# Graph-attention pre-layernorm kernel: how the per-side semaphore records are built

A Trainium2 kernel in raw Bass, reviewed for correctness before it was run.

## The reference

~~~python
import numpy as np
import jax
import jax.numpy as jnp
def _softmax(x, axis=-1):
    return jax.nn.softmax(x, axis=axis)
def _gelu(x):
    return jax.nn.gelu(x, approximate=True)
def _silu(x):
    return jax.nn.silu(x)
def _sigmoid(x):
    return jax.nn.sigmoid(x)
def _layernorm(x, axis=-1, eps=1e-05):
    m = jnp.mean(x, axis=axis, keepdims=True)
    v = jnp.var(x, axis=axis, keepdims=True)
    return (x - m) / jnp.sqrt(v + eps)
def _scatter_add(tgt, idx, src, axis=0):
    return tgt.at[idx].add(src)
def _segment_sum(src, seg, n):
    return jax.ops.segment_sum(src, seg, n)
kernel_name = 'mk_adj_preln_d1_adj_r2_cb8bfc'
def setup_inputs(seed: int=0):
    np.random.seed(seed)
    _w = jnp.asarray
    def _rec_inputs():
        import jax
        import jax.numpy as jnp
        _gk = jax.random.key(seed)
        x = -0.0002928 + 1 * jax.random.normal(jax.random.fold_in(_gk, 1), (4096, 256), jnp.float32)
        _a = jax.random.bernoulli(jax.random.fold_in(_gk, 2), 0.000976562, (4096, 4096))
        adj = _a.astype(jnp.int32)
        return (x, adj)
    x, adj = _rec_inputs()
    def _L0_gnn_setup():
        import jax, jax.numpy as jnp
        import numpy as np
        N_X, N_NEIGH, D_IN, D_HID, D_OUT = (4096, 4096, 256, 32, 128)
        NEG_BIG = -9000000000000000.0
        key = jax.random.key(seed)
        ks = jax.random.split(key, 16)
        s_in = 1.0 / np.sqrt(D_IN)
        s_hid = 1.0 / np.sqrt(D_HID)
        return {'x': jax.random.normal(ks[0], (N_X, D_IN), jnp.float32), 'neigh': jax.random.normal(ks[1], (N_NEIGH, D_IN), jnp.float32), 'adj': jax.random.randint(ks[2], (N_X, N_NEIGH), 0, 2, jnp.int32), 'Wx1': jax.random.uniform(ks[3], (D_IN, D_HID), jnp.float32, -s_in, s_in), 'bx1': jnp.zeros((D_HID,), jnp.float32), 'Wx2': jax.random.uniform(ks[4], (D_HID, D_HID), jnp.float32, -s_hid, s_hid), 'bx2': jnp.zeros((D_HID,), jnp.float32), 'Wn1': jax.random.uniform(ks[5], (D_IN, D_HID), jnp.float32, -s_in, s_in), 'bn1': jnp.zeros((D_HID,), jnp.float32), 'Wn2': jax.random.uniform(ks[6], (D_HID, D_HID), jnp.float32, -s_hid, s_hid), 'bn2': jnp.zeros((D_HID,), jnp.float32), 'Wv': jax.random.uniform(ks[7], (D_IN, D_OUT), jnp.float32, -s_in, s_in), 'bv': jnp.zeros((D_OUT,), jnp.float32), 'Wfx': jax.random.uniform(ks[8], (D_IN, D_OUT), jnp.float32, -s_in, s_in), 'bfx': jnp.zeros((D_OUT,), jnp.float32)}
    _L0_gnn_all = _L0_gnn_setup()
    _L0_gnn_in = {k: v for k, v in _L0_gnn_all.items() if k in ('neigh', 'Wx1', 'bx1', 'Wx2', 'bx2', 'Wn1', 'bn1', 'Wn2', 'bn2', 'Wv', 'bv', 'Wfx', 'bfx')}
    del _L0_gnn_all
    return {'x': x, 'adj': adj, 'L0_gnn_neigh': _L0_gnn_in['neigh'], 'L0_gnn_Wx1': _L0_gnn_in['Wx1'], 'L0_gnn_bx1': _L0_gnn_in['bx1'], 'L0_gnn_Wx2': _L0_gnn_in['Wx2'], 'L0_gnn_bx2': _L0_gnn_in['bx2'], 'L0_gnn_Wn1': _L0_gnn_in['Wn1'], 'L0_gnn_bn1': _L0_gnn_in['bn1'], 'L0_gnn_Wn2': _L0_gnn_in['Wn2'], 'L0_gnn_bn2': _L0_gnn_in['bn2'], 'L0_gnn_Wv': _L0_gnn_in['Wv'], 'L0_gnn_bv': _L0_gnn_in['bv'], 'L0_gnn_Wfx': _L0_gnn_in['Wfx'], 'L0_gnn_bfx': _L0_gnn_in['bfx']}
def reference(x, adj, L0_gnn_neigh, L0_gnn_Wx1, L0_gnn_bx1, L0_gnn_Wx2, L0_gnn_bx2, L0_gnn_Wn1, L0_gnn_bn1, L0_gnn_Wn2, L0_gnn_bn2, L0_gnn_Wv, L0_gnn_bv, L0_gnn_Wfx, L0_gnn_bfx):
    import jax
    import jax.numpy as jnp
    def _L0_gnn_ref(x, neigh, adj, Wx1, bx1, Wx2, bx2, Wn1, bn1, Wn2, bn2, Wv, bv, Wfx, bfx):
        import jax, jax.numpy as jnp
        import numpy as np
        N_X, N_NEIGH, D_IN, D_HID, D_OUT = (4096, 4096, 256, 32, 128)
        NEG_BIG = -9000000000000000.0
        neib_att = jnp.tanh(neigh @ Wn1 + bn1) @ Wn2 + bn2
        value = neigh @ Wv + bv
        x_att = jnp.tanh(x @ Wx1 + bx1) @ Wx2 + bx2
        ws = jnp.einsum('nh,mh->nm', x_att, neib_att)
        ws = jax.nn.leaky_relu(ws, negative_slope=0.01)
        ws = jnp.where(adj > 0, ws, jnp.float32(NEG_BIG))
        ws = jax.nn.softmax(ws, axis=1)
        agg_neib = ws @ value
        out = jnp.concatenate([x @ Wfx + bfx, agg_neib], axis=1)
        return out
    h = jnp.maximum(_layernorm(x, axis=-1), 0.0)
    x = x + _L0_gnn_ref(h, L0_gnn_neigh, adj, L0_gnn_Wx1, L0_gnn_bx1, L0_gnn_Wx2, L0_gnn_bx2, L0_gnn_Wn1, L0_gnn_bn1, L0_gnn_Wn2, L0_gnn_bn2, L0_gnn_Wv, L0_gnn_bv, L0_gnn_Wfx, L0_gnn_bfx)
    return x
_drawn_inputs = setup_inputs
def setup_inputs(seed=0):
    import zlib
    import numpy as np
    out = dict(_drawn_inputs(seed))
    spreads = {'L0_gnn_bx1': (0.0, 2.0),
     'L0_gnn_bx2': (0.0, 0.585),
     'L0_gnn_bn1': (0.0, 2.0),
     'L0_gnn_bn2': (0.0, 2.0),
     'L0_gnn_bv': (0.0, 0.1),
     'L0_gnn_bfx': (0.0, 0.1)}
    factors = {'L0_gnn_Wx1': 8.0, 'L0_gnn_Wx2': 8.0, 'L0_gnn_Wn1': 8.0, 'L0_gnn_Wn2': 8.0}
    for name, (base, spread) in spreads.items():
        noise = np.random.default_rng([zlib.crc32(name.encode()), seed]).standard_normal(out[name].shape)
        drawn = base * np.exp(spread * noise) if base else spread * noise
        out[name] = jnp.asarray(drawn.astype(out[name].dtype))
    for name, factor in factors.items():
        out[name] = (out[name] * factor).astype(out[name].dtype)
    return out
~~~

## The kernel before

This version passed the check below.

~~~python
import concourse.bass as bass
from concourse import mybir
from contextlib import ExitStack
from types import SimpleNamespace
def preln_gnn(nc, x, adj, neigh, Wx1, bx1, Wx2, bx2, Wn1, bn1, Wn2, bn2, Wv, bv, Wfx, bfx, out):
    f32, bf16, i32 = mybir.dt.float32, mybir.dt.bfloat16, mybir.dt.int32
    ALU = mybir.AluOpType
    ACT = mybir.ActivationFunctionType
    AX = mybir.AxisListType
    P = 128
    N, D = x.shape
    M = neigh.shape[0]
    H = Wx1.shape[1]
    DO = Wv.shape[1]
    KD = D // P
    R = 4
    G = N // (P * R)
    GW = P * R
    TW = DO + H
    MC = M // P
    Q = M // 512
    BIG = float(2 ** 100)
    EPS = 1e-5
    assert N == M
    x_v = x.rearrange("(g p r) d -> g p r d", p=P, r=R)
    n_v = neigh.rearrange("(g p r) d -> g p r d", p=P, r=R)
    adj_v = adj.rearrange("(g p r) m -> g p r m", p=P, r=R)
    out_v = out.rearrange("(g p r) d -> g p r d", p=P, r=R)
    ctx = ExitStack()
    with ctx:
        def sb(name, shape, dt=f32):
            return ctx.enter_context(nc.sbuf_tensor(name, shape, dt))
        def sem(name):
            return ctx.enter_context(nc.semaphore(name))
        table = nc.dram_tensor("table", (M, TW), f32).ap()
        tab_w = table.rearrange("(g p r) d -> g p r d", p=P, r=R)
        tab_r = table.rearrange("(c p) d -> p c d", p=P)
        ident = sb("ident", [P, P])
        identb = sb("identb", [P, P], bf16)
        halfneg = sb("halfneg", [P, R])
        w1 = {s: sb(f"w1{s}", [P, KD, H]) for s in "nx"}
        w2 = {s: sb(f"w2{s}", [H, H]) for s in "nx"}
        ww = {s: sb(f"ww{s}", [P, KD, DO]) for s in "nx"}
        b1 = {s: sb(f"b1{s}", [H, 1]) for s in "nx"}
        b2x = sb("b2x", [H, 1])
        b2n = sb("b2n", [P, H])
        bvb = sb("bvb", [P, DO])
        bfb = sb("bfb", [P, DO])
        rows = [sb(f"rows{b}", [P, R, D]) for b in range(2)]
        hgrp = sb("hgrp", [P, R, D])
        rowsT = sb("rowsT", [P, KD, GW])
        tanhT = sb("tanhT", [H, GW])
        tab = [sb(f"tab{b}", [P, R, TW]) for b in range(2)]
        left = [sb(f"left{b}", [P, R, DO]) for b in range(2)]
        xbias = sb("xbias", [P, R, DO])
        stats = sb("stats", [P, R, 6])
        meanvar = sb("meanvar", [P, R, 2])
        vareps = sb("vareps", [P, R])
        rstd = sb("rstd", [P, R])
        shift = sb("shift", [P, R])
        xaT = sb("xaT", [H, N])
        adjt = [sb(f"adjt{b}", [P, M], i32) for b in range(2)]
        masked = sb("masked", [P, M], bf16)
        V = sb("V", [P, MC, DO])
        na = sb("na", [P, MC, H])
        naT = sb("naT", [H, M])
        xag = sb("xag", [H, GW])
        negpart = [sb(f"negpart{k}", [P, 512]) for k in range(2)]
        L = [sb(f"L{b}", [P, M]) for b in range(2)]
        cmax = sb("cmax", [P, Q])
        rmax = sb("rmax", [P, 1])
        nmax = sb("nmax", [P, 1])
        rsum = sb("rsum", [P, 1])
        rinv = sb("rinv", [P, 1])
        PT = [sb(f"PT{k}", [P, 512]) for k in range(2)]
        xres = sb("xres", [P, R, DO])
        right = [sb(f"right{b}", [P, R, DO]) for b in range(2)]
        bank = [ctx.enter_context(nc.psum_tensor(f"bank{k}", [P, 512], f32)) for k in range(8)]
        weights_loaded = sem("weights_loaded")
        zeroed = sem("zeroed")
        ident_ready = sem("ident_ready")
        consts_ready = sem("consts_ready")
        def side(s):
            return SimpleNamespace(
                name=s,
                rows_loaded=[sem(f"rows_loaded_{s}{b}") for b in range(2)],
                T0_copied=sem(f"T0_copied_{s}"), T1_copied=sem(f"T1_copied_{s}"),
                transposed=sem(f"transposed_{s}"), hidden=sem(f"hidden_{s}"), tanh_ready=sem(f"tanh_ready_{s}"),
                wide=sem(f"wide_{s}"), second=sem(f"second_{s}"), wide_copied=sem(f"wide_copied_{s}"),
                second_copied=sem(f"second_copied_{s}"), stored=[sem(f"stored_{s}{b}") for b in range(2)],
            )
        nb, xs = side("n"), side("x")
        stats_ready = sem("stats_ready")
        var_ready = sem("var_ready")
        vareps_ready = sem("vareps_ready")
        rstd_ready = sem("rstd_ready")
        shift_ready = sem("shift_ready")
        h_ready = sem("h_ready")
        xbias_ready = sem("xbias_ready")
        d_table = sem("d_table")
        d_naT = sem("d_naT")
        d_naT_copied = sem("d_naT_copied")
        d_adj = [sem(f"d_adj{b}") for b in range(2)]
        d_mask = sem("d_mask")
        d_xag = sem("d_xag")
        d_score = sem("d_score")
        d_neg = sem("d_neg")
        d_leaky = sem("d_leaky")
        d_rmax = sem("d_rmax")
        d_nmax = sem("d_nmax")
        d_exp = sem("d_exp")
        d_xpose = sem("d_xpose")
        d_pt = [sem(f"d_pt{k}") for k in range(2)]
        d_agg = sem("d_agg")
        d_rinv = sem("d_rinv")
        d_xres = sem("d_xres")
        d_right = sem("d_right")
        d_stored = sem("d_stored")
        pe_gate, dve_gate, pool_gate = sem("pe_gate"), sem("dve_gate"), sem("pool_gate")
        psT = [bank[0], bank[1]]
        psH = bank[2]
        psW = [bank[3], bank[4]]
        psS = [bank[5], bank[6]]
        NW = 14
        block = ctx.enter_context(nc.Block())
        @block.sync
        def _(sp):
            def load(dst, src):
                sp.dma_start(dst, src).then_inc(weights_loaded, 16)
            sp.dma_start(rows[0][:], n_v[0]).then_inc(nb.rows_loaded[0], 16)
            for s, a, b_, c, d_, e in (("n", Wn1, Wn2, Wv, bn1, None), ("x", Wx1, Wx2, Wfx, bx1, None)):
                load(w1[s][:], a.rearrange("(k p) h -> p k h", p=P))
                load(w2[s][:], b_)
                load(ww[s][:], c.rearrange("(k p) h -> p k h", p=P))
                load(b1[s][:], d_.rearrange("(h a) -> h a", a=1))
            load(b2x[:], bx2.rearrange("(h a) -> h a", a=1))
            load(b2n[:], bn2.partition_broadcast(P))
            load(bvb[:], bv.partition_broadcast(P))
            load(bfb[:], bfx.partition_broadcast(P))
            sp.dma_start(rows[1][:], n_v[1]).then_inc(nb.rows_loaded[1], 16)
            with sp.Fori(0, G // 2 - 1) as it:
                for b in range(2):
                    sp.wait_ge(nb.transposed, 2 * (2 * it + b + 1))
                    sp.dma_start(rows[b][:], n_v[2 * it + 2 + b]).then_inc(nb.rows_loaded[b], 16)
            for b in range(2):
                sp.wait_ge(nb.transposed, 2 * (G - 1 + b))
                sp.dma_start(rows[b][:], x_v[b]).then_inc(xs.rows_loaded[b], 16)
            with sp.Fori(0, G // 2 - 1) as it:
                for b in range(2):
                    sp.wait_ge(h_ready, R * (2 * it + b + 1) + 1)
                    sp.wait_ge(xbias_ready, 2 * it + b + 1)
                    sp.dma_start(rows[b][:], x_v[2 * it + 2 + b]).then_inc(xs.rows_loaded[b], 16)
            for b in range(2):
                sp.wait_ge(nb.stored[b], 16 * (G // 2 + 1))
            sp.dma_start(V[:], tab_r[:, :, 0:DO]).then_inc(d_table, 16)
            sp.dma_start(na[:], tab_r[:, :, DO:TW]).then_inc(d_table, 16)
            for r in range(2):
                sp.dma_start(adjt[r][:], adj_v[0, :, r, :]).then_inc(d_adj[r], 16)
            def dense_loads(g, last):
                sp.wait_ge(d_right, R * g + 1)
                sp.dma_start(xres[:], x_v[g, :, :, DO:D]).then_inc(d_xres, 16)
                for r in range(2, R):
                    sp.wait_ge(d_mask, R * g + r - 1)
                    sp.dma_start(adjt[r % 2][:], adj_v[g, :, r, :]).then_inc(d_adj[r % 2], 16)
                for r in range(0 if last else 2):
                    sp.wait_ge(d_mask, R * g + r + 3)
                    sp.dma_start(adjt[r][:], adj_v[g + 1, :, r, :]).then_inc(d_adj[r], 16)
            with sp.Fori(0, G - 1) as g:
                dense_loads(g, False)
            dense_loads(G - 1, True)
        @block.gpsimd
        def _(pool):
            nc.gpsimd.memset(ident[:], 0.0).then_inc(zeroed, 1)
            nc.gpsimd.memset(identb[:], 0.0).then_inc(zeroed, 1)
            nc.gpsimd.memset(halfneg[:], -0.5).then_inc(consts_ready, 1)
            pool.wait_ge(zeroed, 2)
            for m in (ident, identb):
                nc.gpsimd.affine_select(out=m[:], in_=m[:], compare_op=ALU.not_equal, fill=1.0, base=0,
                                        pattern=[[-1, P]], channel_multiplier=1).then_inc(ident_ready, 1)
            pool.wait_ge(weights_loaded, 16 * 12)
            pool.wait_ge(consts_ready, 1)
            with pool.Fori(0, G // 2) as it:
                for b in range(2):
                    j = 2 * it + b
                    pool.wait_ge(xs.rows_loaded[b], 16 * (it + 1))
                    pool.wait_ge(xs.wide_copied, j + 1)
                    nc.gpsimd.tensor_tensor(xbias[:], rows[b][:, :, 0:DO],
                                            bfb[:].unsqueeze(1).to_broadcast([P, R, DO]),
                                            ALU.add).then_inc(xbias_ready, 1)
                    pool.wait_ge(var_ready, R * (j + 1))
                    pool.wait_ge(shift_ready, j + 1)
                    pool.sem_inc(pool_gate, 1)
                    nc.gpsimd.tensor_scalar(vareps[:], meanvar[:, :, 1], EPS, None, ALU.add).then_inc(vareps_ready, 1)
                    pool.wait_ge(vareps_ready, j + 1)
                    pool.wait_ge(h_ready, R * j + 1)
                    nc.gpsimd.tensor_tensor(rstd[:], vareps[:], halfneg[:], ALU.pow).then_inc(rstd_ready, 1)
        @block.tensor
        def _(pe):
            def transposes(sd, j, src):
                for k, copied in enumerate((sd.T0_copied, sd.T1_copied)):
                    pe.wait_ge(copied, j + 1)
                    for r in range(R):
                        last = nc.tensor.transpose(psT[k][:, r * P:(r + 1) * P], src[:, r, k * P:(k + 1) * P], ident[:])
                    last.then_inc(sd.transposed, 1)
            def hidden(sd, j):
                pe.wait_ge(sd.T0_copied, j + 2)
                pe.wait_ge(sd.T1_copied, j + 2)
                pe.wait_ge(sd.tanh_ready, j + 1)
                for k in range(KD):
                    last = nc.tensor.matmul(psH[0:H, :], w1[sd.name][:, k, :], rowsT[:, k, :],
                                            start=k == 0, stop=k == KD - 1)
                last.then_inc(sd.hidden, 1)
            def wide(sd, j, b):
                pe.wait_ge(sd.wide_copied, j + 1)
                for r in range(R):
                    for k in range(KD):
                        last = nc.tensor.matmul(psW[b][:, r * DO:(r + 1) * DO], rowsT[:, k, r * P:(r + 1) * P],
                                                ww[sd.name][:, k, :], start=k == 0, stop=k == KD - 1)
                last.then_inc(sd.wide, 1)
            pe.wait_ge(ident_ready, 2)
            pe.wait_ge(weights_loaded, 16 * 12)
            with pe.Fori(0, G // 2) as it:
                for b in range(2):
                    j = 2 * it + b
                    pe.wait_ge(nb.rows_loaded[b], 16 * (it + 1))
                    transposes(nb, j, rows[b])
                    hidden(nb, j)
                    wide(nb, j, b)
                    pe.wait_ge(nb.tanh_ready, j + 2)
                    pe.wait_ge(nb.second_copied, j + 1)
                    pe.sem_inc(pe_gate, 1)
                    for r in range(R):
                        last = nc.tensor.matmul(psS[b][:, r * H:(r + 1) * H], tanhT[:, r * P:(r + 1) * P], w2["n"][:],
                                                start=True, stop=True)
                    last.then_inc(nb.second, 1)
            pe.wait_ge(nb.wide_copied, G + 1)
            pe.wait_ge(nb.second_copied, G + 1)
            with pe.Fori(0, G // 2) as it:
                for b in range(2):
                    j = 2 * it + b
                    pe.wait_ge(h_ready, R * (j + 1) + 1)
                    transposes(xs, j, hgrp)
                    hidden(xs, j)
                    wide(xs, j, b)
                    pe.wait_ge(xs.tanh_ready, j + 2)
                    pe.wait_ge(xs.second_copied, j + 1)
                    pe.sem_inc(pe_gate, 1)
                    nc.tensor.matmul(psS[b][0:H, :], w2["x"][:], tanhT[:], start=True, stop=True).then_inc(xs.second, 1)
            pe.wait_ge(xs.wide_copied, G + 1)
            pe.wait_ge(xs.second_copied, G + 1)
            pe.wait_ge(d_table, 32)
            for q in range(Q):
                if q >= 2:
                    pe.wait_ge(d_naT_copied, q - 1)
                for c in range(4):
                    last = nc.tensor.transpose(bank[q % 2][0:H, c * P:(c + 1) * P], na[:, 4 * q + c, :], ident[:])
                last.then_inc(d_naT, 1)
            pe.wait_ge(d_naT_copied, Q)
            with pe.Fori(0, G) as g:
                pe.wait_ge(d_xag, g + 1)
                for r in range(R):
                    t = R * g + r
                    pe.wait_ge(d_mask, t + 1)
                    for q in range(Q):
                        pe.wait_ge(d_leaky, Q * t + q + 1)
                        nc.tensor.matmul(bank[q % 2][:], identb[:], masked[:, q * 512:(q + 1) * 512], start=True, stop=False)
                        nc.tensor.matmul(bank[q % 2][:], xag[:, r * P:(r + 1) * P], naT[:, q * 512:(q + 1) * 512],
                                         start=False, stop=True).then_inc(d_score, 1)
                    def weights_T(u):
                        pe.wait_ge(d_pt[u % 2], (Q // 2) * t + u // 2 + 1)
                        for c in range(4):
                            last = nc.tensor.transpose(bank[2 + u % 2][:, c * P:(c + 1) * P],
                                                       L[r % 2][:, (4 * u + c) * P:(4 * u + c + 1) * P], ident[:])
                        last.then_inc(d_xpose, 1)
                    pe.wait_ge(d_exp, t + 1)
                    pe.wait_ge(d_right, t + 1)
                    weights_T(0)
                    for u in range(Q):
                        if u + 1 < Q:
                            weights_T(u + 1)
                        pe.wait_ge(d_pt[u % 2], (Q // 2) * t + u // 2 + 2)
                        for c in range(4):
                            last = nc.tensor.matmul(bank[4][:, 0:DO], PT[u % 2][:, c * P:(c + 1) * P], V[:, 4 * u + c, :],
                                                    start=(u == 0 and c == 0), stop=(u == Q - 1 and c == 3))
                    last.then_inc(d_agg, 1)
        @block.scalar
        def _(act):
            for s in (nb.T0_copied, nb.tanh_ready, xs.T0_copied, xs.tanh_ready, xs.second_copied, h_ready):
                act.sem_inc(s, 1)
            act.wait_ge(weights_loaded, 16 * 12)
            for b in range(2):
                act.sem_inc(nb.stored[b], 16)
                act.sem_inc(xs.stored[b], 16)
            with act.Fori(0, G // 2) as it:
              for b in range(2):
                j = 2 * it + b
                act.wait_ge(nb.transposed, 2 * j + 1)
                nc.scalar.activation(rowsT[:, 0, :], psT[0][:], ACT.Copy).then_inc(nb.T0_copied, 1)
                act.wait_ge(nb.hidden, j + 1)
                nc.scalar.activation(tanhT[:], psH[0:H, :], ACT.Tanh, bias=b1["n"][:]).then_inc(nb.tanh_ready, 1)
                act.wait_ge(nb.wide, j + 1)
                act.wait_ge(nb.second, j + 1)
                act.wait_ge(nb.wide_copied, j + 2)
                act.wait_ge(nb.second_copied, j + 2)
                act.dma_start(tab_w[j], tab[b][:]).then_inc(nb.stored[b], 16)
            with act.Fori(0, G // 2) as it:
                for b in range(2):
                    j = 2 * it + b
                    act.wait_ge(shift_ready, j + 2)
                    for r in range(R):
                        nc.scalar.activation(hgrp[:, r, :], rows[b][:, r, :], ACT.Relu, scale=rstd[:, r:r + 1],
                                             bias=shift[:, r:r + 1]).then_inc(h_ready, 1)
                    act.wait_ge(xs.transposed, 2 * j + 1)
                    nc.scalar.activation(rowsT[:, 0, :], psT[0][:], ACT.Copy).then_inc(xs.T0_copied, 1)
                    act.wait_ge(xs.hidden, j + 1)
                    nc.scalar.activation(tanhT[:], psH[0:H, :], ACT.Tanh, bias=b1["x"][:]).then_inc(xs.tanh_ready, 1)
                    act.wait_ge(xs.second, j + 1)
                    nc.scalar.activation(xaT[:, bass.ds(j * GW, GW)], psS[b][0:H, :], ACT.Identity,
                                         bias=b2x[:]).then_inc(xs.second_copied, 1)
                    act.wait_ge(xs.wide_copied, j + 2)
                    act.dma_start(out_v[j, :, :, 0:DO], left[b][:]).then_inc(xs.stored[b], 16)
            for b in range(2):
                act.wait_ge(xs.stored[b], 16 * (G // 2 + 1))
            act.sem_inc(d_pt[0], 1)
            act.sem_inc(d_stored, 16)
            act.wait_ge(xs.second_copied, G + 1)
            with act.Fori(0, G) as g:
                nc.scalar.activation(xag[:], xaT[:, bass.ds(g * GW, GW)], ACT.Copy).then_inc(d_xag, 1)
                for r in range(R):
                    t = R * g + r
                    for q in range(Q):
                        act.wait_ge(d_score, Q * t + q + 1)
                        act.wait_ge(d_leaky, Q * t + q + 1)
                        nc.scalar.activation(negpart[q % 2][:], bank[q % 2][:], ACT.Relu, scale=-0.99).then_inc(d_neg, 1)
                    act.wait_ge(d_nmax, t + 1)
                    act.wait_ge(d_rinv, t + 1)
                    nc.scalar.activation(L[r % 2][:], L[r % 2][:], ACT.Exp, bias=nmax[:],
                                         accum_out=rsum[:]).then_inc(d_exp, 1)
                    for u in range(0, Q, 2):
                        act.wait_ge(d_xpose, Q * t + u + 1)
                        nc.scalar.activation(PT[0][:], bank[2][:], ACT.Copy).then_inc(d_pt[0], 1)
                act.wait_ge(d_right, R * (g + 1) + 1)
                act.dma_start(out_v[g, :, :, DO:D], right[0][:]).then_inc(d_stored, 16)
            act.wait_ge(d_stored, 16 * (G + 1))
        @block.vector
        def _(dve):
            for s in (nb.T1_copied, nb.wide_copied, nb.second_copied, xs.T1_copied, xs.wide_copied, shift_ready):
                dve.sem_inc(s, 1)
            dve.wait_ge(weights_loaded, 16 * 12)
            with dve.Fori(0, G // 2) as it:
                for b in range(2):
                    j = 2 * it + b
                    dve.wait_ge(nb.transposed, 2 * j + 2)
                    nc.vector.tensor_copy(rowsT[:, 1, :], psT[1][:]).then_inc(nb.T1_copied, 1)
                    dve.wait_ge(nb.wide, j + 1)
                    dve.wait_ge(nb.stored[b], 16 * (it + 1))
                    nc.vector.tensor_tensor(tab[b][:, :, 0:DO], psW[b][:].rearrange("p (r d) -> p r d", r=R),
                                            bvb[:].unsqueeze(1).to_broadcast([P, R, DO]), ALU.add).then_inc(nb.wide_copied, 1)
                    dve.wait_ge(nb.second, j + 1)
                    nc.vector.tensor_tensor(tab[b][:, :, DO:TW], psS[b][:, 0:R * H].rearrange("p (r d) -> p r d", r=R),
                                            b2n[:].unsqueeze(1).to_broadcast([P, R, H]), ALU.add).then_inc(nb.second_copied, 1)
            with dve.Fori(0, G // 2) as it:
                for b in range(2):
                    j = 2 * it + b
                    dve.wait_ge(xs.rows_loaded[b], 16 * (it + 1))
                    for r in range(R):
                        nc.vector.bn_stats(stats[:, r, :], rows[b][:, r, :]).then_inc(stats_ready, 1)
                    dve.wait_ge(stats_ready, R * (j + 1))
                    dve.sem_inc(dve_gate, 1)
                    for r in range(R):
                        nc.vector.bn_aggr(meanvar[:, r, :], stats[:, r, :]).then_inc(var_ready, 1)
                    dve.wait_ge(rstd_ready, j + 1)
                    dve.wait_ge(var_ready, R * (j + 1))
                    nc.vector.scalar_tensor_tensor(shift[:], meanvar[:, :, 0], -1.0, rstd[:], ALU.mult,
                                                   ALU.mult).then_inc(shift_ready, 1)
                    dve.wait_ge(xs.transposed, 2 * j + 2)
                    nc.vector.tensor_copy(rowsT[:, 1, :], psT[1][:]).then_inc(xs.T1_copied, 1)
                    dve.wait_ge(xs.wide, j + 1)
                    dve.wait_ge(xbias_ready, j + 1)
                    dve.wait_ge(xs.stored[b], 16 * (it + 1))
                    nc.vector.tensor_tensor(left[b][:], psW[b][:].rearrange("p (r d) -> p r d", r=R), xbias[:],
                                            ALU.add).then_inc(xs.wide_copied, 1)
            dve.sem_inc(d_leaky, 2)
            dve.sem_inc(d_pt[1], 1)
            dve.sem_inc(d_right, 1)
            dve.sem_inc(d_rinv, 1)
            for q in range(Q):
                dve.wait_ge(d_naT, q + 1)
                nc.vector.tensor_copy(naT[:, q * 512:(q + 1) * 512], bank[q % 2][0:H, :]).then_inc(d_naT_copied, 1)
            with dve.Fori(0, G) as g:
                for r in range(R):
                    t = R * g + r
                    dve.wait_ge(d_adj[r % 2], 32 * g + 16 * (r // 2) + 16)
                    nc.vector.tensor_scalar(masked[:], adjt[r % 2][:], 0.0, -BIG, ALU.is_le, ALU.mult).then_inc(d_mask, 1)
                    for q in range(Q):
                        dve.wait_ge(d_neg, Q * t + q + 1)
                        dve.sem_inc(dve_gate, 1)
                        nc.vector.tensor_tensor_reduce(out=L[r % 2][:, q * 512:(q + 1) * 512], in0=bank[q % 2][:],
                                                       in1=negpart[q % 2][:], scale=1.0, scalar=-3.0e38,
                                                       op0=ALU.add, op1=ALU.max,
                                                       accum_out=cmax[:, q:q + 1]).then_inc(d_leaky, 1)
                    dve.wait_ge(d_leaky, Q * (t + 1) + 2)
                    nc.vector.tensor_reduce(rmax[:], cmax[:], AX.X, ALU.max).then_inc(d_rmax, 1)
                    dve.wait_ge(d_rmax, t + 1)
                    nc.vector.tensor_scalar(nmax[:], rmax[:], -1.0, None, ALU.mult).then_inc(d_nmax, 1)
                    for u in range(1, Q, 2):
                        dve.wait_ge(d_xpose, Q * t + u + 1)
                        nc.vector.tensor_copy(PT[1][:], bank[3][:]).then_inc(d_pt[1], 1)
                    dve.wait_ge(d_exp, t + 1)
                    nc.vector.reciprocal(rinv[:], rsum[:]).then_inc(d_rinv, 1)
                    dve.wait_ge(d_agg, t + 1)
                    dve.wait_ge(d_rinv, t + 2)
                    if r == 0:
                        dve.wait_ge(d_xres, 16 * (g + 1))
                        dve.wait_ge(d_stored, 16 * (g + 1))
                    nc.vector.scalar_tensor_tensor(right[0][:, r, :], bank[4][:, 0:DO], rinv[:], xres[:, r, :],
                                                   ALU.mult, ALU.add).then_inc(d_right, 1)
_INS = ["x", "adj"] + ["L0_gnn_" + n for n in
        ("neigh", "Wx1", "bx1", "Wx2", "bx2", "Wn1", "bn1", "Wn2", "bn2", "Wv", "bv", "Wfx", "bfx")]
def kernel(**inputs):
    import numpy as np
    import concourse.bacc as bacc
    from concourse.bass_utils import run_bass_kernel_spmd
    nc = bacc.Bacc("TRN2", target_bir_lowering=False, num_devices=1)
    arrays, args = {}, []
    for name in _INS:
        a = np.ascontiguousarray(inputs[name])
        arrays[name] = a
        args.append(nc.dram_tensor(name, a.shape, mybir.dt.from_np(a.dtype), kind="ExternalInput").ap())
    args.append(nc.dram_tensor("out", arrays["x"].shape, mybir.dt.float32, kind="ExternalOutput").ap())
    preln_gnn(nc, *args)
    return run_bass_kernel_spmd(nc, [arrays], core_ids=[0]).results[0]["out"]
~~~

## The change

The kernel keeps one record of semaphores for the neighbour side and one for the x side, and passes them to shared helpers such as `transposes`, `hidden` and `wide`. This version builds each record with a small local class, `Side`, whose constructor assigns one attribute per semaphore, and drops the `SimpleNamespace` import. The engine programs, buffers and waits keep their text.

~~~diff
--- before.py
+++ after.py
@@ -1,8 +1,7 @@
 import concourse.bass as bass
 from concourse import mybir
 from contextlib import ExitStack
-from types import SimpleNamespace
 def preln_gnn(nc, x, adj, neigh, Wx1, bx1, Wx2, bx2, Wn1, bn1, Wn2, bn2, Wv, bv, Wfx, bfx, out):
     f32, bf16, i32 = mybir.dt.float32, mybir.dt.bfloat16, mybir.dt.int32
     ALU = mybir.AluOpType
     ACT = mybir.ActivationFunctionType
@@ -79,18 +78,23 @@
         weights_loaded = sem("weights_loaded")
         zeroed = sem("zeroed")
         ident_ready = sem("ident_ready")
         consts_ready = sem("consts_ready")
-        def side(s):
-            return SimpleNamespace(
-                name=s,
-                rows_loaded=[sem(f"rows_loaded_{s}{b}") for b in range(2)],
-                T0_copied=sem(f"T0_copied_{s}"), T1_copied=sem(f"T1_copied_{s}"),
-                transposed=sem(f"transposed_{s}"), hidden=sem(f"hidden_{s}"), tanh_ready=sem(f"tanh_ready_{s}"),
-                wide=sem(f"wide_{s}"), second=sem(f"second_{s}"), wide_copied=sem(f"wide_copied_{s}"),
-                second_copied=sem(f"second_copied_{s}"), stored=[sem(f"stored_{s}{b}") for b in range(2)],
-            )
-        nb, xs = side("n"), side("x")
+        class Side:
+            def __init__(self, s):
+                self.name = s
+                self.rows_loaded = [sem(f"rows_loaded_{s}{b}") for b in range(2)]
+                self.T0_copied = sem(f"T0_copied_{s}")
+                self.T1_copied = sem(f"T1_copied_{s}")
+                self.transposed = sem(f"transposed_{s}")
+                self.hidden = sem(f"hidden_{s}")
+                self.tanh_ready = sem(f"tanh_ready_{s}")
+                self.wide = sem(f"wide_{s}")
+                self.second = sem(f"second_{s}")
+                self.wide_copied = sem(f"wide_copied_{s}")
+                self.second_copied = sem(f"second_copied_{s}")
+                self.stored = [sem(f"stored_{s}{b}") for b in range(2)]
+        nb, xs = Side("n"), Side("x")
         stats_ready = sem("stats_ready")
         var_ready = sem("var_ready")
         vareps_ready = sem("vareps_ready")
         rstd_ready = sem("rstd_ready")
~~~

## The check

The check is the build for the chip, then a run in the instruction-level simulator with its race detector on. The run must end, and the outputs must be finite and agree with the reference within bounds. The ways it can end:

A. it passes
B. a data race: two accesses to the same memory (SBUF, PSUM or DRAM) that nothing orders, a PSUM bank conflict among them
C. a semaphore race: a wait that different increments can meet, or an increment or clear that is not ordered with a wait and can change what the wait sees
D. deadlock or hang: instructions wait on each other for ever, whether the build finds the cycle, the simulator stops, or the run times out
E. NaN or inf turns up in an output or on the way
F. wrong values: finite, but they differ from the reference by more than the check allows
G. a read of memory that was never written or still holds another tile's data, or an access out of bounds
H. the build refuses the kernel: no space, an operand or instruction that the hardware rules do not allow, or a check of the builder such as low-precision accumulation
I. the chip stops the program with an error

## The review, before the run

The diff touches only Python that runs while the kernel is built. The risk is therefore a lost, renamed, shared or reordered semaphore, or a Python scoping error. Any of these would reach the engines through `nb` and `xs`.

**Attributes.** The old record held `name`, `rows_loaded`, `T0_copied`, `T1_copied`, `transposed`, `hidden`, `tanh_ready`, `wide`, `second`, `wide_copied`, `second_copied` and `stored`. The constructor assigns the same twelve. Every use in the engine blocks (`sd.T0_copied`, `nb.stored[b]`, `xs.rows_loaded[b]`, `w1[sd.name]`) finds its attribute.

**Sharing between the two sides.** All assignments go through `self.` inside `__init__`; none sits in the class body. `Side("n")` and `Side("x")` therefore own separate semaphores. Class-level attributes would have merged counts such as `transposed`, but that is not what is written.

**Names and order.** Each f-string equals the old one, and the suffix `n` or `x` keeps names unique. Keyword arguments evaluate left to right, and the constructor lists the semaphores in that same order. Even allocation by order gives the same numbers. There are 13 semaphores per side and about 61 in all, against the 256 on the core, of which some are reserved.

**Scope.** `sem` is a local of `preln_gnn`, and `__init__` closes over it. The comprehensions see the parameter `s`. They stand inside a method, so class-body scoping does not affect them. No attribute begins with a double underscore. `SimpleNamespace` and `side(` have no remaining use.

**Lifetime.** `sem` still enters each semaphore into `ctx`, before `nc.Block()` is entered, as before.

Counts on the semaphores involved, with G = 8, R = 4, Q = 8:
- `weights_loaded`: four loads per side plus four more give 12 × 16 = 192, which matches `16 * 12`.
- `nb.rows_loaded[b]`: one initial load plus three loop trips give 4 × 16; the last PE wait is `16 * (it + 1)` = 64.
- `nb.transposed`: 2 per group, 16 in total. The first x load waits for 14 and the second for 16, so each `rows` buffer has been fully read before it is overwritten.
- `nb.wide_copied` and `nb.second_copied`: primed to 1 by DVE, ending at 9. PE waits for `G + 1` = 9 before the x side reuses `rowsT`, `psW` and `psS`.
- `xs.second_copied`: primed by ACT and incremented by ACT, ending at 9; both final waits ask for `G + 1`.
- `nb.stored[b]`: primed with 16 plus 4 × 16 = 80. SP waits for `16 * (G // 2 + 1)` = 80 before it reads `table`.
- `xs.stored[b]`: the same 80, waited on by ACT.

The dense phase is unchanged, and its counts still close:
- `d_leaky` is primed with 2, so score tile i waits until tile i−2 has left its bank.
- `d_adj[b]` ends at 256, which is the last wait's `32 * 7 + 16 + 16`.
- `d_pt[0]` and `d_pt[1]` are each primed with 1. PE waits for `u // 2 + 1` before overwriting a transpose bank and `u // 2 + 2` before reading `PT`.

**Space and operands.** SBUF use is about 175 KiB per partition, below the roughly 208 KiB that the Trainium skill's SBUF page gives as usable. All eight PSUM banks are allocated as before. No operand, dtype or access pattern changes.

**Numerics and uninitialised reads.** No instruction changes, so the mask bias of `-BIG`, the exp with `nmax` and the bank 4 accumulation behave as in the version that passed.

The place that deserves the least trust is the constructor's attribute list, since one misspelling or swapped name would break a handshake. Compared line by line with the old record, it matches.

Chances: A 0.98, B 0.004, C 0.003, D 0.003, E 0.001, F 0.003, G 0.001, H 0.004, I 0.001.

Forecast: A

## The result

The version passed the check.

## Which parts matter

Each of these was run through the same check:

- the change without its part at lines 4 to 4 (from `from types import SimpleNamespace`) of the kernel before: passed the check

## Why

The passing result agrees with the code: the engine programs still meet the semaphores they met before. The diff replaces how two Python records are built and changes no line that issues an instruction, allocates a buffer or waits. The previous version passed the same check, so what could break is the link between attribute names and semaphores.

**Complete set.** The blocks use `sd.transposed`, `sd.hidden`, `sd.wide`, `nb.tanh_ready`, `xs.second_copied`, `nb.stored[b]`, `xs.rows_loaded[b]` and `w1[sd.name]`, among others. The constructor assigns all twelve old names, from `self.name = s` to `self.stored`. A forgotten one would raise a Python attribute error while the blocks are traced, before any simulation (not run).

**Separate sides.** Each line writes through `self`, as in `self.transposed = sem(f"transposed_{s}")`, so `Side("n")` and `Side("x")` hold different semaphores. If both had shared `transposed`, the neighbour phase would leave it at 2 × 8 = 16. ACT's `act.wait_ge(xs.transposed, 2 * j + 1)` asks for at most 15 and DVE's `2 * j + 2` at most 16. Neither of these waits would then hold anything back, and ACT and DVE could read `psT` while PE writes it (not run).

**Distinct semaphores within a side.** `T0_copied` is primed and incremented by ACT, `T1_copied` by DVE. Giving both attributes one semaphore would let PE's `pe.wait_ge(sd.T0_copied, j + 2)` pass before either copy of group `j`: the two primes and two copies per earlier group already make 2 + 2j. `rowsT` could then be read before the group's data is in it (not run).

**Scope.** `sem` is local to `preln_gnn`, and `__init__` closes over it. The comprehension in `self.rows_loaded = [sem(f"rows_loaded_{s}{b}") for b in range(2)]` stands in a method and sees the parameter `s`. In a class body it would not have seen a class-level `s`.

**Order and lifetime.** The constructor creates semaphores in the order in which the keyword arguments were evaluated. Each is still entered into `ctx` before `nc.Block()`. There are 13 per side and 61 in all, against the 256 on the core, of which some are reserved.

**Import.** The run that kept `from types import SimpleNamespace` beside the new class also passed. Together with the full pass it shows that the import is idle once `Side` exists. Removing it while a use of `SimpleNamespace` remained would have stopped the Python build with a name error (not run).

**Counts.** These keep their old values: `weights_loaded` reaches 12 × 16 = 192, each `nb.stored[b]` reaches 16 + 4 × 16 = 80 before SP reads `table`, and `nb.wide_copied` reaches 9 for PE's `G + 1`.

**What is not settled.** No run altered an attribute inside `Side`, so the failures above are derived from the code. Nor does the evidence show that the two builds are identical, only that both are accepted and meet the bounds.

## On a chip

Nothing shown ran on a chip. The ScalarE page of the Trainium skill says that table results are not fp32-exact and that exp is far from it, so the margin of the `ACT.Exp` and `ACT.Tanh` results there is open. Real DMA and engine timing is open too, and by the code this change adds no new exposure to either.

## The review in hindsight

The forecast was right. The deciding step was to see that the diff acts only while the kernel is built, and then to compare the twelve attributes, the f-strings, the scope of `sem` and `s`, and the order of creation. The remark that assignments go through `self` and not through the class body closed a mistake that could have merged the two sides without a Python error. The end values of `nb.stored[b]`, `nb.transposed` and `d_adj[b]` were counted correctly.

One statement is too strong: "one misspelling or swapped name would break a handshake". A misspelled attribute that the blocks use would stop the Python build. If only the strings passed to `sem` were exchanged between two attributes, each attribute would still hold its own semaphore, and setters and waiters would agree because both go through the attribute. What can break a handshake without a Python error is two attributes, or both sides, holding one semaphore. The review excluded sharing between the two sides explicitly; the separate `sem` call, with its own name, for each attribute excludes it within a side.

## What to carry to other kernels

When a change rebuilds the container that holds semaphores and leaves the engine programs alone, check at least three things: every attribute that is used exists, every attribute of every instance holds its own semaphore, and the helper names are in scope where they are called. Assigning a newly made semaphore through `self` keeps instances apart; an attribute in the class body would be shared by all of them. Before an import is removed, look for remaining uses. Here the version with the import kept and the version without it both passed.
